# A change to a kernel

A Trainium2 kernel in raw Bass. Each change is traced through the code before it is run; then its result is given, and at the end why.

## The inputs

From the reference program:

~~~python
kernel_name = 'mk_decoder_postln_d1_seqx_r4_19af16'
~~~

The reference program's inputs, by name, type and shape:

~~~text
x: float32 [32, 128, 256]
ctx_2048: float32 [32, 128, 512]
mask_BxS2_fk1: float32 [32, 128]
L0_attn_Wq: float32 [256, 256]
L0_attn_Wk: float32 [256, 256]
L0_attn_Wv: float32 [256, 256]
L0_attn_conv_q: float32 [256, 4]
L0_attn_conv_k: float32 [256, 4]
L0_attn_conv_v: float32 [256, 4]
L0_attn_Wb: float32 [256, 4]
L0_attn_fir_s: float32 [256, 3]
L0_attn_fir_m: float32 [256, 15]
L0_attn_fir_l: float32 [256, 64]
L0_attn_gW1: float32 [5376, 512]
L0_attn_gb1: float32 [512]
L0_attn_gW2: float32 [512, 20]
L0_attn_gb2: float32 [20]
L0_attn_log_tau: float32 [4]
L0_attn_eps_logit: float32 [4, 5]
L0_attn_norm_w: float32 [64]
L0_attn_Wo: float32 [256, 256]
L0_xattn_W_src: float32 [512, 512]
L0_xattn_b_src: float32 [512]
L0_xattn_W_tgt: float32 [256, 256]
L0_xattn_b_tgt: float32 [256]
L0_xattn_W_out: float32 [256, 512]
L0_xattn_b_out: float32 [256]
L0_ffn_w_router: float32 [8, 256]
L0_ffn_wg: float32 [8, 256, 352]
L0_ffn_wu: float32 [8, 256, 352]
L0_ffn_wd: float32 [8, 352, 256]
L0_ffn_wg_s: float32 [256, 352]
L0_ffn_wu_s: float32 [256, 352]
L0_ffn_wd_s: float32 [352, 256]
~~~

## The kernel

This version passes the check below. Parts that the changes do not touch are left out, as marked.

~~~python
import math
import concourse.bass as bass
from concourse import mybir
from contextlib import ExitStack, contextmanager
B, L, D = 32, 128, 256
H, DV = 4, 64
NP = 5
TAPS = 4
FIRS = (3, 15, 64)
CTX = 512
XH, XD = 8, 32
GH = 512
NE, EH = 8, 352
KD = D // 128
BLK = 512
BB = BLK // L
NBLK = B * L // BLK
CB = 32
# ... lines 19 to 23 left out
SLOT_TILES = 2 * B + NE
# ... lines 25 to 53 left out
    last = count // 2 - 1
# ... lines 55 to 57 left out
def wide(ap, shape, axis):
    return ap.unsqueeze(axis).broadcast_to(shape)
def staged_pair_loop(eng, count, *stages):
    most = max(lag for _, lag in stages)
    fill = most + most % 2 + 2
    def turn(n):
        for step, lag in stages:
            if 0 <= n - lag < count:
                step((n - lag) // 2, (n - lag) % 2)
    for n in range(fill):
        turn(n)
    with eng.Fori(fill // 2, count // 2) as j:
        for u in range(2):
            for step, lag in stages:
                step(j + (u - lag) // 2, (u - lag) % 2)
    for n in range(count, count + most):
        turn(n)
# ... lines 75 to 77 left out
    last = max(lag for _, _, lag in steps)
# ... lines 79 to 116 left out
def build_constants(nc, M):
    with signals(nc) as signal, ExitStack() as ctx:
# ... lines 119 to 126 left out
        block = ctx.enter_context(nc.Block())
        @block.sync
        def _(sp):
            sp.dma_start(logtau[:, :], M.log_tau.partition_broadcast(128)).then_inc(loaded, 16)
            sp.dma_start(epsl[:, :, :], M.eps_logit.partition_broadcast(128)).then_inc(loaded, 16)
            sp.dma_start(M.gb2[:, :], M.gb2_dram.partition_broadcast(128)).then_inc(loaded, 16)
            sp.dma_start(norm_w[0:DV, :], M.norm_w_dram).then_inc(loaded, 16)
            sp.dma_start(norm_w[DV:128, :], M.norm_w_dram).then_inc(loaded, 16)
            sp.dma_start(M.wo[:, :, :], M.wo_dram.rearrange("(k p) n -> p k n", p=128)).then_inc(loaded, 16)
            sp.dma_start(M.gw2[:, :, :], M.gw2_dram.rearrange("(k p) n -> p k n", p=128)).then_inc(loaded, 16)
            sp.dma_start(M.gb1[:, :], M.gb1_dram).then_inc(loaded, 16)
            sp.dma_start(M.stat_scale[:, :], M.stat_scale_dram).then_inc(loaded, 16)
            sp.wait_ge(loaded, 144)
        @block.gpsimd
        def _(pool):
            pool.memset(M.ident[:, :], 0.0).then_inc(zeroed, 1)
            pool.memset(M.causal[:, :], 1.0).then_inc(zeroed, 1)
            pool.memset(M.minus_half[:, :], -0.5)
            pool.memset(M.plus_half[:, :], 0.5)
            pool.memset(M.euler[:, :], 2.718281828459045)
            pool.wait_ge(zeroed, 2)
            pool.affine_select(out=M.ident[:, :], in_=M.ident[:, :], compare_op=ALU.not_equal, fill=1.0,
                               base=0, pattern=[[-1, 128]], channel_multiplier=1)
            pool.affine_select(out=M.causal[:, :], in_=M.causal[:, :], compare_op=ALU.is_ge, fill=0.0,
                               base=0, pattern=[[1, 128]], channel_multiplier=-1)
        @block.scalar
        def _(act):
            act.wait_ge(loaded, 144)
            act.activation(softp[:, 0, :], logtau[:, :], ACT.Abs).then_inc(act_step, 1)
            act.wait_ge(act_step, 1)
            act.activation(softp[:, 1, :], softp[:, 0, :], ACT.Exp, scale=-1.0).then_inc(act_step, 1)
            act.wait_ge(act_step, 2)
            act.activation(softp[:, 2, :], softp[:, 1, :], ACT.Ln, bias=1.0).then_inc(act_step, 1)
            act.activation(epsl[:, :, :], epsl[:, :, :], ACT.Exp, scale=-1.0).then_inc(act_step, 1)
        @block.vector
        def _(dve):
            steps = [0]
            def link(ins):
                steps[0] += 1
                ins.then_inc(dve_step, 1)
                dve.wait_ge(dve_step, steps[0])
            dve.wait_ge(loaded, 144)
            for k in range(KD):
                link(dve.tensor_scalar(M.wo[:, k, :], M.wo[:, k, :], norm_w[:, 0:1], None, ALU.mult))
            dve.wait_ge(act_step, 4)
            link(dve.tensor_scalar(logtau[:, :], logtau[:, :], 0.0, 0.5, ALU.max, ALU.add))
            link(dve.tensor_tensor(logtau[:, :], logtau[:, :], softp[:, 2, :], ALU.add))
            link(dve.reciprocal(M.inv_tau[:, :], logtau[:, :]))
            link(dve.tensor_scalar(epsl[:, :, :], epsl[:, :, :], 1.0, None, ALU.add))
            link(dve.reciprocal(epsl[:, :, :], epsl[:, :, :]))
            link(dve.tensor_scalar(M.floor[:, :, :], epsl[:, :, :], 0.2, None, ALU.mult))
            link(dve.tensor_reduce(M.keep[:, :], M.floor[:, :, :], AX.X, ALU.add))
            link(dve.tensor_scalar(M.keep[:, :], M.keep[:, :], -1.0, 1.0, ALU.mult, ALU.add))
def project(nc, M):
# ... lines 181 to 183 left out
    with signals(nc) as signal, ExitStack() as ctx:
        def sb(name, shape):
            return ctx.enter_context(nc.sbuf_tensor(name, shape, fp32))
# ... lines 187 to 228 left out
        block = ctx.enter_context(nc.Block())
# ... lines 230 to 232 left out
        def _(sp):
            for i, w in enumerate((M.wq_dram, M.wk_dram, M.wv_dram)):
                sp.dma_start(wqkv[:, i, :, :], w.rearrange("(k p) n -> p k n", p=128)).then_inc(weights_in, 16)
            for i, w in enumerate((M.conv_q_dram, M.conv_k_dram, M.conv_v_dram)):
                sp.dma_start(taps[:, i, :, :], w.rearrange("(k p) n -> p k n", p=128)).then_inc(weights_in, 16)
            sp.dma_start(wb[:, :, :], M.wb_dram.rearrange("(k p) n -> p k n", p=128)).then_inc(weights_in, 16)
            def load_x(j, u):
                sp.wait_ge(small_done[u], j)
                sp.dma_start(xT[:, u, :, :],
                             M.xT_dram[:, bass.ds((2 * j + u) * BLK, BLK)].rearrange("(k p) n -> p k n", p=128)
                             ).then_inc(xT_in[u], 16)
                sp.wait_ge(gate_step, 2 * j + u)
                sp.dma_start(gpart[:, u, :, :], M.gw1s_dram[:, bass.ds((2 * j + u) * GPART, GPART), :]
                             ).then_inc(gate_in[u], 16)
            pair_loop(sp, NBLK, load_x)
        @block.tensor
        def _(pe):
# ... lines 250 to 258 left out
            def derived(j, u):
# ... lines 260 to 273 left out
                for g in range(BB // 2):
                    pe.wait_ge(v_kept, 2 * n + g)
                    for q in (2 * g, 2 * g + 1):
                        for t in range(KD):
                            at = (q % 2) * D + t * 128
# ... lines 279 to 282 left out
                    for q in (2 * g, 2 * g + 1):
                        for h in range(H):
                            rows = slice((h % 2) * DV, (h % 2) * DV + DV)
                            at = (2 * (q % 2) + h // 2) * L
# ... lines 287 to 293 left out
        def _(act):
# ... lines 295 to 302 left out
            def silu(j, u, m):
# ... lines 304 to 347 left out
        def _(dve):
# ... lines 349 to 371 left out
            def decays(j, u):
# ... lines 373 to 385 left out
                dve.tensor_tensor(M.beta_r[:, here, :], tanh_b[:, u, :, :], ssq[:, u, :, H:2 * H],
                                  ALU.mult).then_inc(decay_step, 1)
                dve.wait_ge(decay_step, 3 * n + 2)
                dve.tensor_tensor(M.decay[:, here, :], M.beta_r[:, here, :], ssq[:, u, :, H:2 * H],
                                  ALU.mult).then_inc(decay_step, 1)
                dve.wait_ge(decay_step, 3 * n + 3)
                dve.tensor_scalar(neg_decay[:, u, :, :], M.decay[:, here, :], -1.0, None,
                                  ALU.mult).then_inc(decay_done, 1)
                dve.wait_ge(decay_done, n + 1)
                dve.wait_ge(nd_stored[u], 16 * (NC + 1) * j)
                for q in range(BB):
                    dve.wait_ge(gram_done[u], 2 * j + q // 2 + 1)
                    dve.tensor_tensor(ndG[:, u, q, :, :].rearrange("p (a b) t -> p b a t", b=2),
# ... lines 399 to 402 left out
                                      ALU.mult).then_inc(nd_done, 1)
            skewed_pair_loop(dve, NBLK, convolutions, decays)
        @block.gpsimd
        def _(pool):
            def square_qk(j, u):
                n = 2 * j + u
                pool.wait_ge(small_done[u], j)
                for t in range(2 * KD):
                    pool.wait_ge(silu_done, NT * n + t + 1)
                    pool.tensor_tensor(squares[:, u, t, :], qkv[:, u, t, :], qkv[:, u, t, :],
                                       ALU.mult).then_inc(squares_done, 1)
# ... lines 414 to 428 left out
            done = NBLK + 1
            for half in (4, 2, 1):
                pool.wait_ge(gate_step, done)
# ... lines 432 to 434 left out
            pool.wait_ge(gate_step, done)
            pool.tensor_scalar(M.gw1s[:, :], gsum[:, 0, :], M.stat_scale[:, 0:1], None, ALU.mult)
def invert_and_filter(nc, M):
    NFIR = len(FIRS)
    with signals(nc) as signal, ExitStack() as ctx:
        def sb(name, shape):
            return ctx.enter_context(nc.sbuf_tensor(name, shape, fp32))
# ... lines 442 to 461 left out
        block = ctx.enter_context(nc.Block())
        @block.sync
        def _(sp):
            sp.dma_start(nd[:, :, :, :], M.nd_dram.rearrange("b h (c i) j -> (b h) c i j", i=CB)).then_inc(nd_in, 16)
            sp.wait_ge(blank, 2)
            def load(j, u):
                n = 2 * j + u
                for w in range(2):
                    sp.wait_ge(half_done[w], n)
                    block_of = bass.ds(2 * n + w, 1)
                    sp.dma_start(toep[SHORT:REACH, w, 0:2, :, :].rearrange("p f t c -> p (f t c)"),
                                 M.fir_dram[block_of, SHORT:REACH, 0:2 * QUART * TC].rearrange("k p n -> p (k n)")).then_inc(toep_in[w], 16)
                    sp.dma_start(toep[:, w, 2, :, :].rearrange("p t c -> p (t c)"),
                                 M.fir_dram[block_of, :, 2 * QUART * TC:3 * QUART * TC].rearrange("k p n -> p (k n)")).then_inc(toep_in[w], 16)
# ... lines 476 to 498 left out
        def _(pool):
            pool.memset(toep[:, :, :, :, :], 0.0).then_inc(blank, 1)
            pool.memset(window[:, :, :, :, :], 0.0).then_inc(blank, 1)
        @block.tensor
        def _(pe):
            def filters(j, u):
                n = 2 * j + u
                pe.wait_ge(window_in[u], 16 * NQ * (j + 1))
                pe.wait_ge(fir_kept[u], PIECES * j)
                for w in range(2):
                    pe.wait_ge(toep_in[w], 32 * (n + 1))
                    for c in range(TC):
                        mm = pe.matmul(psum[0:NFIR * QUART, u, TC * w + c, :], toep[:, w, :, :, c].rearrange("p f t -> p (f t)"),
                                       window[:, u, :, :, TC * w + c].rearrange("p q b -> p (q b)"), start=True, stop=True)
                    mm.then_inc(half_done[w], 1)
            pair_loop(pe, NFC, filters)
        @block.scalar
        def _(act):
            def keep(j, u):
                n = 2 * j + u
                act.wait_ge(half_done[1], n + 1)
                for q in range(NQ):
                    for f in range(NFIR):
                        act.activation(M.filtered[q * QUART:(q + 1) * QUART, f, bass.ds(n, 1), :, :].rearrange("p k b c -> p (k b) c"),
                                       psum[f * QUART:(f + 1) * QUART, u, :, q * B:(q + 1) * B].rearrange("p c b -> p b c"),
                                       ACT.Copy).then_inc(fir_kept[u], 1)
            pair_loop(act, NFC, keep)
        @block.vector
        def _(dve):
# ... lines 528 to 534 left out
            for i in range(1, CB):
                for g in range(2):
# ... lines 537 to 540 left out
                    dve.tensor_tensor(p, inv[:, blocks, 0:i, 0:i], wide(nd[:, blocks, i, 0:i], [128, 2, i, i], 2),
                                      ALU.mult).then_inc(inv_mul[g], 1)
# ... lines 543 to 547 left out
def mix_paths(nc, M):
    P, W, PW = 2, DV * H, 2 * DV * H
    PAIRS = B // P
    with signals(nc) as signal, ExitStack() as ctx:
        def sb(name, shape):
            return ctx.enter_context(nc.sbuf_tensor(name, shape, fp32))
# ... lines 554 to 634 left out
        block = ctx.enter_context(nc.Block())
# ... lines 636 to 676 left out
        def _(pe):
            def scores(j, u):
# ... lines 679 to 681 left out
                for t in range(P):
                    for h in range(H):
                        rows = slice((h % 2) * DV, (h % 2) * DV + DV)
                        at = (2 * t + h // 2) * L
# ... lines 686 to 689 left out
            def cross_blocks(j, u):
# ... lines 691 to 695 left out
                for t in range(P):
                    for h in range(H):
                        at = h * (L - CB)
# ... lines 699 to 701 left out
            def solve_rows(c):
                rows = slice(c * CB, c * CB + CB)
                def step(j, u):
# ... lines 705 to 711 left out
                    for t in range(P):
                        for h in range(H):
                            at = t * W + h * DV
# ... lines 715 to 718 left out
            def delta_rows(j, u):
# ... lines 720 to 722 left out
                for t in range(P):
                    for h in range(H):
                        at = t * W + h * DV
# ... lines 726 to 734 left out
            def hidden_x(m):
                def step(j, u):
# ... lines 737 to 743 left out
                    at = (m % 2) * P * L
# ... lines 745 to 749 left out
            def hidden_stats(g):
                def step(j, u):
# ... lines 752 to 754 left out
                    for m in (2 * g, 2 * g + 1):
                        at = (m % 2) * P * L
# ... lines 757 to 768 left out
            def mixedT(j, u):
# ... lines 770 to 772 left out
                for t in range(P):
                    for k in range(KD):
                        at = k * P * L + t * L
# ... lines 776 to 791 left out
        def _(act):
# ... lines 793 to 831 left out
            def gelu(g):
                def step(j, u):
# ... lines 834 to 836 left out
                    for m in (2 * g, 2 * g + 1):
                        at = (m % 2) * P * L
# ... lines 839 to 868 left out
        def _(dve):
            def heads(ap):
                return ap.rearrange("p (h d) -> p h d", d=DV)
            def mask_scores(j, u):
# ... lines 873 to 875 left out
                dve.tensor_tensor(att[:, :, :, :].rearrange("p u (a b) t -> p b (u a) t", b=2),
                                  psum[:, EVEN:ODD + 1, :].rearrange("p b (a t) -> p b a t", t=L),
                                  wide(wide(M.causal[:, :], [128, 2 * P, L], 1), [128, 2, 2 * P, L], 1),
                                  ALU.mult).then_inc(masked, 1)
            def scale_delta(j, u):
# ... lines 881 to 884 left out
                dve.tensor_tensor(heads(delta[:, u, :, :].rearrange("p b w -> p (b w)")), heads(psum[:, DELTA, :]),
                                  wide(M.rq[:, pairs(j, u), :].rearrange("p b h -> p (b h)"), [128, P * H, DV], 2),
                                  ALU.mult).then_inc(delta_kept, 1)
# ... lines 888 to 909 left out
            def shift_logits(j, u):
                i = 2 * j + u
                dve.wait_ge(logits_mm, i + 1)
                dve.tensor_tensor(lg[:, :, :, :].rearrange("p b h f -> p b (h f)"),
                                  psum[:, LOGITS, 0:P * H * NP].rearrange("p (b n) -> p b n", b=P),
                                  wide(M.gb2[:, :], [128, P, H * NP], 1), ALU.add).then_inc(logits_step, 1)
                dve.wait_ge(logits_step, 3 * i + 1)
                dve.tensor_tensor(lg[:, :, :, :], lg[:, :, :, :],
                                  wide(wide(M.inv_tau[:, :], [128, H, NP], 2), [128, P, H, NP], 1),
                                  ALU.mult).then_inc(logits_step, 1)
# ... lines 920 to 924 left out
            def probabilities(j, u):
# ... lines 926 to 931 left out
                dve.tensor_tensor(hsum[:, 3, :, :], hsum[:, 2, :, :], wide(M.keep[:, :], [128, P, H], 1),
                                  ALU.mult).then_inc(probs_step, 1)
                dve.wait_ge(probs_step, 4 * i + 3)
                dve.tensor_tensor(ex[:, :, :, :], ex[:, :, :, :], wide(hsum[:, 3, :, :], [128, P, NP, H], 2),
                                  ALU.mult).then_inc(probs_step, 1)
# ... lines 937 to 951 left out
            def mix_norm(j, u):
# ... lines 953 to 957 left out
                dve.tensor_scalar(mean_sq[:, 1, :], mean_sq[:, 0, :], 1.0 / DV, 1e-5, ALU.mult, ALU.add).then_inc(mean_made, 1)
            def scale_mix(j, u):
# ... lines 960 to 962 left out
                dve.tensor_tensor(own, own, wide(mix_r[:, :], [128, P * H, DV], 2), ALU.mult).then_inc(mix_scaled, 1)
# ... lines 964 to 980 left out
            def ln_shift(j, u):
# ... lines 982 to 984 left out
                dve.scalar_tensor_tensor(out=ln_s[:, :], in0=mv[:, :, 0], scalar=-1.0, in1=ln_r[:, :], op0=ALU.mult,
                                         op1=ALU.mult).then_inc(shift_made, 1)
# ... lines 987 to 1032 left out
def attend(nc, M):
    SCALE = 1.0 / math.sqrt(XD)
    NK = CTX // 128
    with signals(nc) as signal, ExitStack() as ctx:
        def sb(name, shape):
            return ctx.enter_context(nc.sbuf_tensor(name, shape, fp32))
# ... lines 1039 to 1063 left out
        upd = sb("update", [128, 2, D])
        updT = sb("updateT", [128, 2, KD, L])
        y = sb("residual2", [128, 2, D])
        x2 = sb("x2_tile", [128, 2, D])
# ... lines 1068 to 1101 left out
        block = ctx.enter_context(nc.Block())
        NF, NB = 3, 7
        @block.sync
        def _(sp):
# ... lines 1106 to 1114 left out
            def load(j, u):
                n = 2 * j + u
                if not is_first(j):
                    sp.wait_ge(front_mm[u], NF * j - 1)
                sp.wait_ge(queries_kept[u], j)
                sp.wait_ge(mask_made[u], j)
                sp.wait_ge(val_done[u], j)
                sp.dma_start(mcol[:, u, :], M.mask_col_dram[bass.ds(n * L, L), :]).then_inc(loaded[u], 16)
                sp.dma_start(mrow[:, u, :], M.mask_dram[bass.ds(n, 1), :].rearrange("b t -> (b t)").partition_broadcast(128)
                             ).then_inc(loaded[u], 16)
                sp.dma_start(cT[:, u, :, :], M.ctxT_dram[:, bass.ds(n * L, L)].rearrange("(k p) n -> p k n", p=128)
                             ).then_inc(loaded[u], 16)
            def store(j, u):
                n = 2 * j + u
                sp.wait_ge(back_ev[u], NB * j + 6)
                sp.dma_start(M.x2T_dram[:, bass.ds(n * L, L)].rearrange("(k p) n -> p k n", p=128), x2T[:, u, :, :]
                             ).then_inc(x2T_stored[u], 16)
                sp.wait_ge(x2_kept[u], j + 1)
                sp.dma_start(M.x2_dram[n * L:n * L + L, :], M.x2[:, n, :]).then_inc(x2_stored, 16)
# ... lines 1134 to 1155 left out
        def _(pe):
# ... lines 1157 to 1184 left out
            def scores(j, u):
                pe.wait_ge(queries_kept[u], j + 1)
                pe.wait_ge(scores_ev[1 - u], j + u)
                for h in range(XH):
                    rows = slice((h % 4) * XD, (h % 4) * XD + XD)
                    at = (h // 4) * 2 * L
# ... lines 1191 to 1275 left out
        def _(dve):
            dve.memset(val[:, :, :, XD:XD + 1], 1.0).then_inc(ones_set, 1)
            dve.wait_ge(weights_in, 8 * 16)
            def masks(j, u):
                dve.wait_ge(loaded[u], 48 * (j + 1))
                dve.tensor_scalar(shut[:, u, :], mrow[:, u, :], 0.0, -1e30, ALU.is_equal, ALU.mult).then_inc(mask_made[u], 1)
# ... lines 1282 to 1302 left out
            def scale_scores(j, u):
# ... lines 1304 to 1307 left out
                dve.scalar_tensor_tensor(out=sc[:, u, :, :],
                                         in0=spsum[:, :, :].rearrange("p b (a t) -> p (b a) t", t=2 * L)[:, :, 0:L],
                                         scalar=SCALE, in1=wide(shut[:, u, :], [128, XH, L], 1),
                                         op0=ALU.mult, op1=ALU.add).then_inc(scores_ev[u], 1)
# ... lines 1312 to 1316 left out
            def divide(j, u):
# ... lines 1318 to 1321 left out
                dve.tensor_tensor(upd[:, u, :].rearrange("p (h d) -> p h d", d=XD), av[:, :, 0:XD],
                                  wide(den[:, u, :], [128, XH, XD], 2), ALU.mult).then_inc(back_ev[u], 1)
# ... lines 1324 to 1334 left out
            def normalize(j, u):
                dve.wait_ge(power_done[u], j + 1)
                dve.wait_ge(x2_kept[u], j)
                dve.tensor_scalar(x2[:, u, :], y[:, u, :], mv[:, u, 0:1], bn[:, u, 0:1], ALU.subtract,
                                  ALU.mult).then_inc(x2_done[u], 1)
# ... lines 1340 to 1350 left out
        def _(pool):
            pool.wait_ge(weights_in, 8 * 16)
            def bias_x1(j, u):
                pool.wait_ge(x1_copied[u], j + 1)
                pool.wait_ge(front_ev[u], NF * j)
                pool.tensor_tensor(x1b[:, u, :], x1[:, u, :], b_out[:, :], ALU.add).then_inc(x1_biased[u], 1)
            def shift(j, u):
                pool.wait_ge(max_done[u], j + 1)
                pool.tensor_tensor(sc[:, u, :, :], sc[:, u, :, :], wide(mx[:, u, :], [128, XH, L], 2),
                                   ALU.subtract).then_inc(shifted[u], 1)
            def power(j, u):
                pool.wait_ge(power_asked[u], j + 1)
                pool.tensor_tensor(bn[:, u, 0:1], mv[:, u, 1:2], M.minus_half[:, 0:1], ALU.pow).then_inc(power_done[u], 1)
            overlapped_pairs(pool, B, (power, 0, 1), (shift, 0, 0), (power, 1, 1), (shift, 1, 0),
                             (bias_x1, 0, -1), (bias_x1, 1, -1))
class SharedExpert:
    GATE, UP, DOWN = 0, 1, 4
    def __init__(self, nc, M, signal, ctx, name, first):
        def sb(what, shape):
            return ctx.enter_context(nc.sbuf_tensor(f"{name}_{what}", shape, fp32))
        self.M, self.first = M, first
# ... lines 1372 to 1381 left out
    def load(self, sp, i):
        if i >= 2:
            sp.wait_ge(self.chunk_mm, HT * (i - 1))
        at = (self.first + i) * BLK
        sp.dma_start(self.x2T[:, i % 2, :, :], self.M.x2T_dram[:, at:at + BLK].rearrange("(k p) n -> p k n", p=128)
                     ).then_inc(self.x2T_in[i % 2], 16)
# ... lines 1388 to 1398 left out
    def silu(self, act, i, t):
# ... lines 1400 to 1405 left out
    def hidden(self, dve, i, t):
# ... lines 1407 to 1410 left out
        dve.tensor_tensor(self.hidT[rows, i % 2, t, :], self.psum[rows, 2 * (c % 2) + self.UP, :],
                          self.gate[rows, c % 2, :], ALU.mult).then_inc(self.hid_done, 1)
    def down(self, pe, i):
        pe.wait_ge(self.hid_done, HT * (i + 1))
        for g in range(2):
            if i >= 1:
                pe.wait_ge(self.base_done, 2 * i + g - 1)
            for q in (2 * g, 2 * g + 1):
                at = (q % 2) * D
                for t in range(HT):
                    mm = pe.matmul(self.psum[:, self.DOWN + g, at:at + D], self.hidT[0:HR[t], i % 2, t, q * L:q * L + L],
                                   self.M.wd[0:HR[t], NE, t, :], start=(t == 0), stop=(t == HT - 1))
            mm.then_inc(self.down_mm, 1)
    def add(self, dve, i, g):
        b = BB * (self.first + i) + 2 * g
        dve.wait_ge(self.down_mm, 2 * i + g + 1)
        dve.tensor_tensor(self.M.base[:, b:b + 2, :], self.psum[:, self.DOWN + g, :].rearrange("p (q c) -> p q c", c=D),
                          self.M.x2[:, b:b + 2, :], ALU.add).then_inc(self.base_done, 1)
def route(nc, M):
    with signals(nc) as signal, ExitStack() as ctx:
        def sb(name, shape, dt=fp32):
            return ctx.enter_context(nc.sbuf_tensor(name, shape, dt))
        SET = 8
        SETS = 2 * B // SET
        share = SharedExpert(nc, M, signal, ctx, "early", 0)
        ones = sb("ones", [128, 128])
        before = sb("before", [128, 128])
        rank8 = sb("rank8", [128, NE])
        slots = sb("slots", [128, SLOT_TILES])
# ... lines 1440 to 1452 left out
        cnt = sb("counts", [128, NE])
        cnti = sb("counts_int", [128, NE], mybir.dt.int32)
        ends = [sb(f"ends{i}", [128, NE]) for i in range(2)]
        nt = sb("tiles_of", [128, NE])
        posf = sb("posf", [128, B])
# ... lines 1458 to 1464 stand in the diff
        in_row = sb("choice_in_row", [128, 2, SET, L])
        in_unit = sb("token_in_unit", [128, 4, SET, SLOT_TILES])
        counts_psum = ctx.enter_context(nc.psum_tensor("counts_psum", [128, 2, B * NE], fp32))
        table = ctx.enter_context(nc.psum_tensor("table_psum", [128, SLOT_TILES], fp32))
        prefix, totals = counts_psum[:, 0, :], counts_psum[:, 1, :]
# ... lines 1470 to 1474 left out
        counted = signal("counted")
        placed = signal("placed")
        unit_step = signal("token_unit_step")
        unit_made = signal("token_unit_made")
        row_made = signal("choice_row_made")
        table_mm = signal("table_mm")
        block = ctx.enter_context(nc.Block())
        @block.sync
        def _(sp):
            for i in range(EARLY):
                share.load(sp, i)
        @block.tensor
        def _(pe):
# ... lines 1488 to 1493 left out
            def slot_table(c):
                pe.wait_ge(row_made, c + 1)
                pe.wait_ge(unit_made, c + 1)
                for n in range(SET):
                    mm = pe.matmul(table[:, :], in_row[:, c % 2, n, :], in_unit[:, c % 4, n, :],
                                   start=(c == 0 and n == 0), stop=(c == SETS - 1 and n == SET - 1))
# ... lines 1500 to 1521 left out
        def _(act):
            for i in range(EARLY):
                for t in range(HT):
                    share.silu(act, i, t)
                if i == 1:
                    act.wait_ge(asked, 1)
                    act.activation(exps[:, :, :], diff[:, :, :], ACT.Exp).then_inc(answered, 1)
                    act.activation(pr[:, 1, :], d2[:, :], ACT.Exp).then_inc(answered, 1)
        @block.vector
        def _(dve):
            steps = [0]
            def link(ins):
                steps[0] += 1
                ins.then_inc(dve_step, 1)
                dve.wait_ge(dve_step, steps[0])
# ... lines 1537 to 1581 left out
            for i in range(2):
                link(dve.tensor_tensor(tie[:, :, :], hot[i][:, :, :], start[:, :, :], ALU.mult))
                link(dve.tensor_reduce(posf[:, :], tie[:, :, :], AX.X, ALU.add))
                dve.tensor_copy(M.place[:, i, :], posf[:, :]).then_inc(placed, 1)
                dve.wait_ge(placed, i + 1)
            link(dve.tensor_scalar(part[0][:, :, :], M.place[:, :, :], L - 1, None, ALU.bitwise_and))
            link(dve.tensor_scalar(part[1][:, :, :], M.place[:, :, :], 7, None, ALU.logical_shift_right))
            link(dve.tensor_copy(unitf[:, :], part[1][:, :, :].rearrange("p i b -> p (i b)")))
            link(dve.tensor_copy(rowf[:, :], part[0][:, :, :].rearrange("p i b -> p (i b)")))
            def rows_of(c):
                shape = [128, SET, SLOT_TILES]
                if c >= 4:
                    dve.wait_ge(table_mm, c - 3)
                dve.tensor_tensor(in_unit[:, c % 4, :, :], wide(unitf[:, SET * c:SET * c + SET], shape, 2),
                                  wide(slots[:, :], shape, 1), ALU.is_equal).then_inc(unit_step, 1)
                if c >= 2:
                    dve.wait_ge(table_mm, c - 1)
                dve.tensor_tensor(in_row[:, c % 2, :, :], wide(rowf[:, SET * c:SET * c + SET], [128, SET, L], 2),
                                  wide(lane[:, :], [128, SET, L], 1), ALU.is_equal).then_inc(row_made, 1)
# ... lines 1601 to 1617 left out
            link(dve.tensor_tensor(past[:, :, :], wide(slots[:, :], [128, SLOT_TILES, NE], 2),
                                   wide(end[:, :], [128, SLOT_TILES, NE], 1), ALU.is_ge))
            link(dve.tensor_reduce(ef[:, :], past[:, :, :], AX.X, ALU.add))
            link(dve.tensor_scalar(ef[:, :], ef[:, :], float(NE - 1), None, ALU.min))
            link(dve.tensor_copy(M.expert_of[:, :], ef[:, :]))
# ... lines 1623 to 1632 left out
            link(dve.tensor_tensor(pr[:, 1, :], pr[:, 1, :], pr[:, 0, :], ALU.mult))
            link(dve.tensor_tensor(rsum[:, :], pr[:, 0, :], pr[:, 1, :], ALU.add))
            link(dve.tensor_scalar(rsum[:, :], rsum[:, :], 1e-20, None, ALU.add))
            share.hidden(dve, 3, 2)
            link(dve.reciprocal(rsum[:, :], rsum[:, :]))
# ... lines 1638 to 1644 stand in the diff
        def _(pool):
            pool.memset(ones[:, :], 1.0).then_inc(made, 1)
            pool.memset(before[:, :], 1.0).then_inc(made, 1)
            pool.iota(rank8[:, :], pattern=[[-1, NE]], base=NE, channel_multiplier=0,
# ... lines 1649 to 1657 stand in the diff
                               base=0, pattern=[[1, 128]], channel_multiplier=-1).then_inc(made, 1)
            for c in range(SETS):
# ... lines 1660 to 1666 stand in the diff
            return ctx.enter_context(nc.sbuf_tensor(name, shape, fp32))
        def pair(name):
            return [signal(f"{name}{u}") for u in range(2)]
        rows = sb("unit_rows", [128, 2, D])
        rowsT = sb("rowsT", [128, 2, KD, L])
# ... lines 1672 to 1674 left out
        done = sb("unit_out", [128, 2, D])
# ... lines 1676 to 1683 left out
        hidT_mm = pair("unit_hidT_mm")
        hidT_done = pair("unit_hidT_done")
        down_mm = pair("unit_down_mm")
        down_done = pair("unit_down_done")
        stored = pair("unit_stored")
# ... lines 1689 to 1701 stand in the diff
            def choose(what):
                def step(j, u):
                    chosen[what] = pe.value_load(M.expert_of[0:1, bass.ds(2 * j + u, 1)], min_val=0, max_val=NE - 1)
                return step
            def turn_rows(j, u):
# ... lines 1707 to 1711 left out
            def gate_up(j, u):
                pe.wait_ge(rowsT_done[u], j + 1)
                pe.wait_ge(hid_done[u], j)
                for bank, w in ((GATE, M.wg), (UP, M.wu)):
                    for k in range(KD):
                        mm = pe.matmul(psum[:, u, bank, 0:EH], rowsT[:, u, k, :],
                                       w[:, bass.ds(chosen["gate_up"], 1), k, :].rearrange("p e n -> p (e n)"),
# ... lines 1719 to 1726 left out
            def down(j, u):
                pe.wait_ge(hidT_done[u], j + 1)
                pe.wait_ge(down_done[u], j)
                for t in range(HT):
                    mm = pe.matmul(psum[:, u, DOWN, 0:D], hidT[0:HR[t], u, t, :],
                                   M.wd[0:HR[t], bass.ds(chosen["down"], 1), t, :].rearrange("p e n -> p (e n)"),
                                   start=(t == 0), stop=(t == HT - 1))
                mm.then_inc(down_mm[u], 1)
            staged_pair_loop(pe, SLOT_TILES, (choose("down"), 3), (choose("gate_up"), 1), (down, 3), (turn_hidden, 2),
                             (gate_up, 1), (turn_rows, 0))
        @block.scalar
        def _(act):
            def copy_rows(j, u):
# ... lines 1740 to 1743 left out
            def silu(j, u):
# ... lines 1745 to 1747 left out
            def copy_hidden(j, u):
                act.wait_ge(hidT_mm[u], j + 1)
                act.wait_ge(down_mm[u], j)
                act.activation(hidT[:, u, 0:HT - 1, :], psum[:, u, TURN, 0:(HT - 1) * L].rearrange("p (k t) -> p k t", t=L),
# ... lines 1752 to 1763 stand in the diff
                dve.wait_ge(gate_done[u], j + 1)
                dve.wait_ge(hidT_mm[u], j)
                dve.tensor_tensor(hid[:, u, :], psum[:, u, UP, 0:EH], gate[:, u, :], ALU.mult).then_inc(hid_done[u], 1)
            def copy_out(j, u):
                dve.wait_ge(down_mm[u], j + 1)
                dve.wait_ge(stored[u], 16 * j)
                dve.tensor_copy(done[:, u, :], psum[:, u, DOWN, 0:D]).then_inc(down_done[u], 1)
            staged_pair_loop(dve, SLOT_TILES, (multiply, 1), (copy_out, 2))
# ... lines 1772 to 1777 stand in the diff
            return ctx.enter_context(nc.sbuf_tensor(name, shape, fp32))
        share = SharedExpert(nc, M, signal, ctx, "late", EARLY)
        got = sb("gathered", [128, NBUF, 2, D])
        bn = sb("ln_stats3", [128, B, 6])
# ... lines 1782 to 1785 left out
        gathered = [signal(f"gathered{i}") for i in range(NBUF)]
        summed = signal("summed")
# ... lines 1788 to 1791 left out
        normed = signal("normed")
        out_stored = signal("out_stored")
        block = ctx.enter_context(nc.Block())
        @block.tensor
        def _(pe):
            for i in range(LATE):
                share.chunk(pe, i, 0)
                if i > 0:
                    share.down(pe, i - 1)
                share.chunk(pe, i, 1)
                share.chunk(pe, i, 2)
            share.down(pe, LATE - 1)
        @block.gpsimd
        def _(pool):
            def power(q):
                cols = slice(G * q, G * q + G)
# ... lines 1808 to 1830 stand in the diff
            for i in range(LATE):
                for t in range(HT):
                    share.silu(act, i, t)
            for b in range(B):
                act.wait_ge(shift_done, b // G + 1)
                act.activation(M.x2[:, b, :], M.x2[:, b, :], ACT.Identity, scale=rstd[:, b:b + 1],
                               bias=shift[:, b:b + 1]).then_inc(normed, 1)
        @block.vector
        def _(dve):
            count = [0]
            def link(ins):
                count[0] += 1
                ins.then_inc(steps, 1)
# ... lines 1844 to 1850 stand in the diff
                                             op1=ALU.add).then_inc(summed, 1)
                    dve.wait_ge(summed, 2 * b + i + 1)
                link(dve.bn_stats(bn[:, b, :], M.x2[:, b, :]))
                link(dve.bn_aggr(mv[:, b, :], bn[:, b, :]))
            def ask_power(q):
                cols = slice(G * q, G * q + G)
                dve.tensor_scalar(var[:, cols], mv[:, cols, 1], 1e-5, None, ALU.add).then_inc(var_done, 1)
            def shifts(q):
                cols = slice(G * q, G * q + G)
                dve.wait_ge(rstd_done, q + 1)
                dve.scalar_tensor_tensor(out=shift[:, cols], in0=mv[:, cols, 0], scalar=-1.0, in1=rstd[:, cols],
                                         op0=ALU.mult, op1=ALU.mult).then_inc(shift_done, 1)
            for b in range(B):
                sum_rows(b)
                if b % G == G - 1:
                    ask_power(b // G)
                    if b // G >= 2:
                        shifts(b // G - 2)
                i, at = divmod(b - 1, 6)
                if b >= 1 and at == 0 and i < LATE:
                    share.hidden(dve, i, 0)
                if b >= 1 and at == 1 and 1 <= i <= LATE:
                    share.add(dve, i - 1, 0)
                    share.add(dve, i - 1, 1)
                if b >= 1 and at == 2 and i < LATE:
                    share.hidden(dve, i, 1)
                if b >= 1 and at == 4 and i < LATE:
                    share.hidden(dve, i, 2)
            shifts(B // G - 2)
            shifts(B // G - 1)
def program(nc, M, out):
    with ExitStack() as ctx:
        def sb(name, shape, dt=fp32):
            return ctx.enter_context(nc.sbuf_tensor(name, shape, dt))
        M.value = sb("value", [128, NFC, B, FC])
        M.ident = sb("ident", [128, 128])
        M.minus_half = sb("minus_half", [128, 1])
        with ExitStack() as mixing:
            def mix(name, shape):
                return mixing.enter_context(nc.sbuf_tensor(name, shape, fp32))
# ... lines 1891 to 1907 left out
            M.filtered = mix("filtered", [128, len(FIRS), NFC, B, FC])
            invert_and_filter(nc, M)
            mix_paths(nc, M)
        M.logits = sb("router_logits", [128, B, NE])
        M.weight = sb("expert_weight", [128, B, 2])
# ... lines 1913 to 1918 stand in the diff
        M.wd = sb("wd", [128, NE + 1, HT, D])
        attend(nc, M)
        M.base = M.value[:, :, :, :].rearrange("p k b c -> p (k b c)").rearrange("p (b d) -> p b d", d=D)
        route(nc, M)
        experts(nc, M)
        combine(nc, M, out)
def kernel(**inputs):
# ... lines 1926 to 1930 left out
    tokens = B * L
    x = a["x"].reshape(tokens, D)
# ... lines 1933 to 1940 left out
    arrays = dict(
        x=x, xT=x.T, ctxT=a["ctx_2048"].reshape(tokens, CTX).T, mask=a["mask_BxS2_fk1"],
# ... lines 1943 to 1949 left out
        b_key=f["xattn_b_src"][0:D].reshape(KD, 128).T, mask_col=a["mask_BxS2_fk1"].reshape(tokens, 1),
# ... lines 1951 to 1954 left out
    M = Memory()
    given = {}
    ap = {}
    for name, v in arrays.items():
        v = np.ascontiguousarray(v)
        given[f"in_{name}"] = v
        ap[name] = nc.dram_tensor(f"in_{name}", v.shape, mybir.dt.from_np(v.dtype), kind="ExternalInput").ap()
    M.x_dram, M.xT_dram, M.ctxT_dram, M.mask_dram = ap["x"], ap["xT"], ap["ctxT"], ap["mask"]
    M.mask_col_dram, M.b_key_dram = ap["mask_col"], ap["b_key"]
    M.wq_dram, M.wk_dram, M.wv_dram, M.wb_dram = ap["wq"], ap["wk"], ap["wv"], ap["wb"]
    M.conv_q_dram, M.conv_k_dram, M.conv_v_dram = ap["conv_q"], ap["conv_k"], ap["conv_v"]
    M.fir_dram, M.gw1_dram, M.gw1s_dram, M.gb1_dram = ap["fir"], ap["gw1"], ap["gw1s"], ap["gb1"]
    M.gw2_dram, M.gb2_dram, M.log_tau, M.eps_logit = ap["gw2"], ap["gb2"], ap["log_tau"], ap["eps_logit"]
    M.norm_w_dram, M.wo_dram, M.stat_scale_dram = ap["norm_w"], ap["wo"], ap["stat_scale"]
    M.w_srcT_dram, M.b_src_dram, M.w_tgtT_dram, M.b_tgt_dram = ap["w_srcT"], ap["b_src"], ap["w_tgtT"], ap["b_tgt"]
    M.w_outT_dram, M.b_out_dram, M.w_routerT_dram = ap["w_outT"], ap["b_out"], ap["w_routerT"]
    M.wg_dram, M.wu_dram, M.wd_dram = ap["wg"], ap["wu"], ap["wd"]
    M.wg_s_dram, M.wu_s_dram, M.wd_s_dram = ap["wg_s"], ap["wu_s"], ap["wd_s"]
    M.qT_dram = nc.dram_tensor("qT", [D, tokens], fp32).ap()
    M.kT_dram = nc.dram_tensor("kT", [D, tokens], fp32).ap()
    M.nd_dram = nc.dram_tensor("nd", [B, H, L, CB], fp32).ap()
    M.ndg_dram = nc.dram_tensor("ndg", [B, L, H * L], fp32).ap()
# ... lines 1977 to 1983 stand in the diff
    return r.results[0]["out"].reshape(B, L, D)
~~~

## The check

Each version is built for the chip and then run in the instruction-level simulator with its race detector on. The run must end, and the outputs must be finite and agree with the reference within bounds. A version can fail by a data race, a semaphore race, a deadlock, NaN or inf, wrong values, a read of memory that it has not written, or a refusal by the build. The simulator fills memory that was never written with NaN and refuses most reads of bytes that still belong to an earlier tile. The race detector takes semaphore waits and drains, with what follows from them, as order. Queue order serves between TensorE's matmuls and transposes, except in the row-tile case below; on another engine it does not order a compute instruction's write after an earlier compute instruction's read, whatever the distance. It also counts as data races, when nothing orders them, two engines on one PSUM bank and 32-partition quadrant, reads included; two matmuls from different row tiles of one tiling mode into one bank and quadrant; and two Pool instructions in which different Q7 cores both read or both write the same 16 partitions, the cores being counted from each operand's start partition. A wait on an engine's compute instruction covers its earlier compute instructions. Most reads of SBUF or PSUM bytes last written under another tensor's name are refused, padding included.

## Change 1, to the kernel above

~~~diff
--- before.py
+++ after.py
@@ -1458,7 +1458,8 @@
         past = sb("past", [128, SLOT_TILES, NE])
         ef = sb("expert_f", [128, SLOT_TILES])
         lane = sb("lane", [128, L])
-        token = sb("token", [128, B])
+        spare = sb("spare_row_of_slot", [128, SLOT_TILES])
+        choice = sb("choice", [128, 2, B])
         part = [sb(f"{what}_int", [128, 2, B], mybir.dt.uint32) for what in ("row", "unit")]
         rowf = sb("row_of_choice", [128, 2 * B])
         unitf = sb("unit_of_choice", [128, 2 * B])
@@ -1638,7 +1639,13 @@
             for i in range(2):
                 link(dve.tensor_tensor(M.weight[:, :, i], pr[:, i, :], rsum[:, :], ALU.mult))
             dve.wait_ge(table_mm, SETS)
-            link(dve.tensor_copy(M.token_of[:, :], table[:, :]))
+            link(dve.scalar_tensor_tensor(out=ef[:, :], in0=table[:, :], scalar=0.0, in1=spare[:, :], op0=ALU.is_equal,
+                                          op1=ALU.mult))
+            link(dve.tensor_tensor(ef[:, :], ef[:, :], table[:, :], ALU.add))
+            link(dve.tensor_copy(M.choice_of[:, :], ef[:, :]))
+            link(dve.tensor_scalar(ef[:, :], table[:, :], -1.0, 0.0, ALU.add, ALU.max))
+            link(dve.tensor_copy(M.token_of[:, :], ef[:, :]))
+            link(dve.tensor_scalar(M.token_of[:, :], M.token_of[:, :], 1, None, ALU.logical_shift_right))
             share.add(dve, EARLY - 1, 0)
             share.add(dve, EARLY - 1, 1)
         @block.gpsimd
@@ -1649,9 +1656,11 @@
                       allow_small_or_imprecise_dtypes=True)
             pool.iota(slots[:, :], pattern=[[1, SLOT_TILES]], base=0, channel_multiplier=0,
                       allow_small_or_imprecise_dtypes=True)
+            pool.iota(spare[:, :], pattern=[[L, SLOT_TILES]], base=1 + 2 * B * L, channel_multiplier=1,
+                      allow_small_or_imprecise_dtypes=True)
             pool.iota(lane[:, :], pattern=[[1, L]], base=0, channel_multiplier=0,
                       allow_small_or_imprecise_dtypes=True)
-            pool.iota(token[:, :], pattern=[[L, B]], base=0, channel_multiplier=1,
+            pool.iota(choice[:, :, :], pattern=[[1, 2], [2 * L, B]], base=1, channel_multiplier=2,
                       allow_small_or_imprecise_dtypes=True).then_inc(made, 1)
             pool.wait_ge(made, 3)
             pool.affine_select(out=before[:, :], in_=before[:, :], compare_op=ALU.is_gt, fill=0.0,
@@ -1660,7 +1669,7 @@
                 sets = in_unit[:, c % 4, :, :]
                 at = SET * c % B
                 pool.wait_ge(unit_step, c + 1)
-                pool.tensor_tensor(sets, sets, wide(token[:, at:at + SET], [128, SET, SLOT_TILES], 2), ALU.mult).then_inc(unit_made, 1)
+                pool.tensor_tensor(sets, sets, wide(choice[:, SET * c // B, at:at + SET], [128, SET, SLOT_TILES], 2), ALU.mult).then_inc(unit_made, 1)
 def experts(nc, M):
     with signals(nc) as signal, ExitStack() as ctx:
         def sb(name, shape):
@@ -1689,13 +1698,26 @@
         block = ctx.enter_context(nc.Block())
         @block.gpsimd
         def _(pool):
-            for n in range(SLOT_TILES):
+            def gather(n):
                 u = n % 2
                 if n >= 2:
                     pool.wait_ge(turned[u], n // 2)
                 pool.indirect_dma_start(out=rows[:, u, :], out_offset=None, in_=M.x2_dram[:, :],
                                         in_offset=bass.IndirectOffsetOnAxis(ap=M.token_of[:, n:n + 1], axis=0)
                                         ).then_inc(rows_in[u], 16)
+            def scatter(n):
+                u = n % 2
+                pool.wait_ge(down_done[u], n // 2 + 1)
+                pool.indirect_dma_start(out=M.outs_dram[:, :],
+                                        out_offset=bass.IndirectOffsetOnAxis(ap=M.choice_of[:, n:n + 1], axis=0),
+                                        in_=done[:, u, :], in_offset=None).then_inc(stored[u], 16)
+            for n in range(-2, SLOT_TILES + 3):
+                if n >= 3:
+                    scatter(n - 3)
+                if n + 2 < SLOT_TILES:
+                    gather(n + 2)
+            for u in range(2):
+                pool.wait_ge(stored[u], 16 * (SLOT_TILES // 2))
         @block.tensor
         def _(pe):
             chosen = {}
@@ -1752,12 +1774,7 @@
                                ACT.Copy)
                 act.activation(hidT[0:HR[-1], u, HT - 1, :], psum[0:HR[-1], u, TURN, (HT - 1) * L:HT * L],
                                ACT.Copy).then_inc(hidT_done[u], 1)
-            def store(j, u):
-                act.wait_ge(down_done[u], j + 1)
-                act.dma_start(M.outs_dram[bass.ds((2 * j + u) * L, L), :], done[:, u, :]).then_inc(stored[u], 16)
-            staged_pair_loop(act, SLOT_TILES, (copy_hidden, 2), (silu, 1), (copy_rows, 0), (store, 3))
-            for u in range(2):
-                act.wait_ge(stored[u], 16 * (SLOT_TILES // 2))
+            staged_pair_loop(act, SLOT_TILES, (copy_hidden, 2), (silu, 1), (copy_rows, 0))
         @block.vector
         def _(dve):
             def multiply(j, u):
@@ -1772,6 +1789,7 @@
 def combine(nc, M, out):
     NBUF = 8
     G = 4
+    AFTER = 5 * G
     LATE = SHARED - EARLY
     with signals(nc) as signal, ExitStack() as ctx:
         def sb(name, shape):
@@ -1808,23 +1826,27 @@
                 pool.wait_ge(var_done, q + 1)
                 pool.tensor_tensor(rstd[:, cols], var[:, cols], M.minus_half[:, 0:1].broadcast_to([128, G]), ALU.pow
                                    ).then_inc(rstd_done, 1)
+            for q in range(B // G):
+                power(q)
+        @block.sync
+        def _(sp):
+            share.load(sp, 0)
+            share.load(sp, 1)
+            def store(b):
+                sp.wait_ge(normed, b + 1)
+                sp.dma_start(out[b * L:b * L + L, :], M.x2[:, b, :]).then_inc(out_stored, 16)
             for b in range(B):
                 if b >= NBUF:
-                    pool.wait_ge(summed, 2 * (b - NBUF + 1))
-                for i in range(2):
-                    pool.indirect_dma_start(out=got[:, b % NBUF, i, :], out_offset=None, in_=M.outs_dram[:, :],
-                                            in_offset=bass.IndirectOffsetOnAxis(ap=M.place[:, i, b:b + 1], axis=0)
-                                            ).then_inc(gathered[b % NBUF], 16)
-                if b % G == G - 1 and b >= 2 * G - 1:
-                    power(b // G - 1)
-            power(B // G - 1)
-        @block.sync
-        def _(sp):
-            for i in range(LATE):
-                share.load(sp, i)
-            for b in range(B):
-                sp.wait_ge(normed, b + 1)
-                sp.dma_start(out[b * L:b * L + L, :], M.x2[:, b, :]).then_inc(out_stored, 16)
+                    sp.wait_ge(summed, 2 * (b - NBUF + 1))
+                at = 1 + 2 * L * b
+                sp.dma_start(got[:, b % NBUF, :, :], M.outs_dram[at:at + 2 * L, :].rearrange("(t i) c -> t i c", i=2)
+                             ).then_inc(gathered[b % NBUF], 16)
+                if b % 6 == 1 and 2 <= b // 6 < LATE:
+                    share.load(sp, b // 6)
+                if b >= AFTER:
+                    store(b - AFTER)
+            for b in range(B - AFTER, B):
+                store(b)
             sp.wait_ge(out_stored, 16 * B)
         @block.scalar
         def _(act):
@@ -1844,7 +1866,7 @@
                 dve.wait_ge(steps, count[0])
             def sum_rows(b):
                 r = b % NBUF
-                dve.wait_ge(gathered[r], 32 * (b // NBUF + 1))
+                dve.wait_ge(gathered[r], 16 * (b // NBUF + 1))
                 for i in range(2):
                     dve.scalar_tensor_tensor(out=M.x2[:, b, :] if i else M.base[:, b, :], in0=got[:, r, i, :],
                                              scalar=M.weight[:, b, i:i + 1], in1=M.base[:, b, :], op0=ALU.mult,
@@ -1913,6 +1935,7 @@
         M.place = sb("row_of_token", [128, 2, B], mybir.dt.uint32)
         M.expert_of = sb("expert_of_unit", [128, SLOT_TILES], mybir.dt.uint32)
         M.token_of = sb("token_of_slot", [128, SLOT_TILES], mybir.dt.uint32)
+        M.choice_of = sb("choice_of_slot", [128, SLOT_TILES], mybir.dt.uint32)
         M.x2 = sb("x2", [128, B, D])
         M.wg = sb("wg", [128, NE + 1, KD, EH])
         M.wu = sb("wu", [128, NE + 1, KD, EH])
@@ -1977,7 +2000,7 @@
     M.inv_dram = nc.dram_tensor("inv", [B, H, L, CB], fp32).ap()
     M.x2T_dram = nc.dram_tensor("x2T", [D, tokens], fp32).ap()
     M.x2_dram = nc.dram_tensor("x2_rows", [tokens, D], fp32).ap()
-    M.outs_dram = nc.dram_tensor("outs", [SLOT_TILES * L, D], fp32).ap()
+    M.outs_dram = nc.dram_tensor("outs", [1 + 2 * tokens + SLOT_TILES * L, D], fp32).ap()
     out = nc.dram_tensor("out", [tokens, D], fp32, kind="ExternalOutput").ap()
     program(nc, M, out)
     r = run_bass_kernel_spmd(nc, [given], core_ids=[0])
~~~

### Trace

1. Hunks in order.
 - `route` buffers: `token` goes; `spare` [128,72] and `choice` [128,2,32] come.
 - DVE tail: one copy from `table` becomes six linked instructions through `ef` into `M.choice_of` and `M.token_of`.
 - Pool: an iota for `spare`, another for `choice`, and a new operand in the `in_unit` product.
 - `experts` Pool: gathers plus indirect scatters of `done` to `outs_dram`, on `stored`. ACT loses its stores and final waits.
 - `combine`: Pool keeps only `power`; SP does direct loads into `got`, late `share.load` calls and delayed stores; `gathered` counts 16 per use.
 - `program`/`kernel`: `M.choice_of` is new; `outs_dram` grows to 1+8192+9216 = 17409 rows.

2. Does `choice` hold what the later code decodes? `pattern=[[1, 2], [2 * L, B]], base=1, channel_multiplier=2` gives 1 + i + 256b + 2p. The last value is 1+1+7936+254 = 8192. The product reads `choice[:, SET * c // B, at:at + SET]`: c=0 gives i=0, b 0..7; c=3 gives i=0, b 24..31; c=4 gives i=1, b 0..7; c=7 gives i=1, b 24..31. `unitf` is flattened "p i b", so columns 8c..8c+7 are the same choices. The two agree.

3. Who orders the new iotas? The `choice` iota increments `made` to 3, and `pool.wait_ge(made, 3)` stands before any product. The `spare` iota is earlier on Pool. DVE reads `spare` after `dve.wait_ge(table_mm, SETS)`; that matmul waited on `unit_made`, a later Pool instruction, so the chain covers `spare`. Every operand starts at partition 0, so each Q7 core keeps to its own partitions.

4. Decode on DVE. An occupied slot holds a single choice v in 1..8192, a free one 0; both are exact in fp32.
 - `scalar_tensor_tensor` yields (v==0)·spare, and the add gives v or spare. Only `table` lies in PSUM, so the one-PSUM-input rule of the Trainium skill's PSUM page holds.
 - `spare` is 8193 + 128n + p, at most 8193+9088+127 = 17408, the last row of 17409.
 - `-1.0, 0.0, ALU.add, ALU.max` gives v-1 = 2·token + i, or 0; the uint32 shift by 1 gives the token, 4095 at most. The same op on uint32 data appears in the printed `part[1]` line.
 - Could `ef` be reused too soon? Its prior reader, the copy to `M.expert_of`, is linked, and every new step is linked too. The in-place shift of `token_of` follows its linked copy.
 - Can PE touch the table's bank during the three reads? The table matmuls have ended by the wait; the printed `down` targets the shared expert's own `psum`, a different tensor.

5. Does the unrolled Pool loop in `experts` deadlock? Trips n=-2,-1 issue gathers 0 and 1. n=0 issues gather(2) after `turned[0]` ≥ 1; n=1 gather(3); n=2 gather(4). n=3 runs scatter(0), waiting `down_done[0]` ≥ 1, then gather(5). PE turn 3 runs down(0) before turn_rows(3), and gather(3) is already out. DVE turn 2 does multiply(1), then copy_out(0), so PE turn 3 finds the hidden tile it needs.
 Middle, n=30: scatter(27) needs PE turn 30, whose rows came from trip 28. down(27) needs copy_out(25), which needs scatter(23), issued at trip 26. No cycle.
 End: gather(71) at n=69, scatter(71) at n=74, the last value of `range(-2, SLOT_TILES + 3)`. Each `stored[u]` reaches 16·36 = 576, the final wait.

6. Can two DMAs feed one semaphore at once? scatter(n+2) waits for copy_out(n+2), which waits `stored[u]` ≥ 16·j, with scatter(n) landed. The same wait protects `done[:, u, :]` from being overwritten. gather(n+2) waits for the turn of n, after `rows_in[u]`. Both close.

7. Do scatters collide in DRAM? scatter(n) and scatter(n+1) may be in flight together. Choice rows are unique since each choice has one slot; spare rows differ by slot. Within one DMA all 128 indices are also distinct, which the DMA page's warning about repeated scatter indices asks for. By actual addresses there is no overlap. Whether a dynamic write is judged more coarsely is not shown.

8. ACT without `store`: most lag 2, fill 4, `Fori(2, 36)`, tail n=72,73. In the loop copy_hidden takes 2..69, and the tail finishes 70,71. The removed final waits reappear on Pool, so all outputs land before the block ends.

9. Are the rows read in `combine` written? `at = 1 + 2*L*b` spans 256 rows; b=31 reads 7937..8192. Every choice is placed, so rows 1..8192 are written. "(t i) c -> t i c" puts choice i of token t in `got[:, r, i, :]`, matching `M.weight[:, b, i:i + 1]`. Row 0 and spare rows are never read. `M.place` loses this reader, harmlessly.

10. `got` reuse: at b=8 SP waits `summed` ≥ 2, at b=31 ≥ 48, both sums of tile b-8. DVE waits `gathered[r]` ≥ 16·(b//8+1), one DMA of 16 per use, each serialised by the `summed` wait.

11. Can SP's in-order waits deadlock? The printed `share.hidden(dve, 3, 2)` beside `share.add(dve, EARLY - 1, 0)` suggests EARLY = 4, so LATE = 4 for eight blocks. load(2) comes at SP b=13, load(3) at b=19.
 load(2) waits `chunk_mm` ≥ 3; chunk c=2 needs c=0's banks, freed by hidden(0,0) at DVE b=1. DVE wants block 2 at b=13, and got(13) preceded load(2). load(3) waits ≥ 6; c=5 needs hidden c=3, DVE b=7. DVE wants block 3 at b=19.

12. The tight one is store(0) at SP b=20. ACT runs every silu before any norm, so `normed` ≥ 1 needs silu(3,2), c=11. With buffers alternating by c%2 it needs hidden c=9, `share.hidden(dve, 3, 0)` at DVE b=19. down(2) before it on PE needs hidden c=8 (b=17) and `base_done` ≥ 4, add(1) at b=14. All need `got` only up to 19, issued before store(0). hidden(3,1), at b=21, would block SP, but it is c=10, the other parity. The waits in `chunk` and `silu` are left out, so this rests on the printed c%2 indexing.
 store(11) at b=31 needs `shifts(2)`, DVE b=19. Closed.

13. Pool `power(q)` waits `var_done` q+1 in order; shifts(0) at DVE b=11 needs only power(0). The last stores follow the final shifts, and `out_stored` reaches 512.

14. Space: `route` gains 288+256-128 = 416 B plus 288 B kept through later stages. The total cannot be formed from the printed lines; growth is small.

15. Weighing: no printed line yields a fault. The riskiest new accesses are the overlapping scatters, closed by the distinct `choice`/`spare` rows, and the SP wait in store(0), closed by `AFTER = 5 * G` putting got(19) and load(3) ahead of it. The forecast is a pass, with residual risk in unseen waits and in how indirect writes are judged.

Verdict before the run: it passes the check (chance of passing: 83 in 100).

### Result

The version passed the check. It also gave the right result on a Trainium2 chip.

## Why change 1 passed

A near version failed with a data race:

~~~text
RaceCondition: Single-core race (core 0)
WRITE(outs) without proper synchronization with prior op WRITE(outs) that updates unit_stored0 to 544, but this WRITE only waited on unit_stored0 >= 528 since its last clear or decrement (40 increments before that are not counted). Both are SDMA packets (numbered per (queue, engine) ring, over the whole run, in the order their producers registered them): prior is packet #137 on SWDGE queue 0 (qPoolDynamic) engine 15; current is packets on SWDGE queue 0 (qPoolDynamic) engines 0,1,2,3,4,5,6,7,8,9,10,11,12,13,14,15 (#139 on engine 0): one is a single packet on engine 15 and the other is sprayed o [cut]
[cut]
~~~

From that version to this one:

~~~diff
--- before.py
+++ after.py
@@ -1459,4 +1459,5 @@
         ef = sb("expert_f", [128, SLOT_TILES])
         lane = sb("lane", [128, L])
+        spare = sb("spare_row_of_slot", [128, SLOT_TILES])
         choice = sb("choice", [128, 2, B])
         part = [sb(f"{what}_int", [128, 2, B], mybir.dt.uint32) for what in ("row", "unit")]
@@ -1639,5 +1640,8 @@
                 link(dve.tensor_tensor(M.weight[:, :, i], pr[:, i, :], rsum[:, :], ALU.mult))
             dve.wait_ge(table_mm, SETS)
-            link(dve.tensor_copy(M.choice_of[:, :], table[:, :]))
+            link(dve.scalar_tensor_tensor(out=ef[:, :], in0=table[:, :], scalar=0.0, in1=spare[:, :], op0=ALU.is_equal,
+                                          op1=ALU.mult))
+            link(dve.tensor_tensor(ef[:, :], ef[:, :], table[:, :], ALU.add))
+            link(dve.tensor_copy(M.choice_of[:, :], ef[:, :]))
             link(dve.tensor_scalar(ef[:, :], table[:, :], -1.0, 0.0, ALU.add, ALU.max))
             link(dve.tensor_copy(M.token_of[:, :], ef[:, :]))
@@ -1652,4 +1656,6 @@
                       allow_small_or_imprecise_dtypes=True)
             pool.iota(slots[:, :], pattern=[[1, SLOT_TILES]], base=0, channel_multiplier=0,
+                      allow_small_or_imprecise_dtypes=True)
+            pool.iota(spare[:, :], pattern=[[L, SLOT_TILES]], base=1 + 2 * B * L, channel_multiplier=1,
                       allow_small_or_imprecise_dtypes=True)
             pool.iota(lane[:, :], pattern=[[1, L]], base=0, channel_multiplier=0,
@@ -1995,5 +2001,5 @@
     M.x2T_dram = nc.dram_tensor("x2T", [D, tokens], fp32).ap()
     M.x2_dram = nc.dram_tensor("x2_rows", [tokens, D], fp32).ap()
-    M.outs_dram = nc.dram_tensor("outs", [1 + 2 * tokens, D], fp32).ap()
+    M.outs_dram = nc.dram_tensor("outs", [1 + 2 * tokens + SLOT_TILES * L, D], fp32).ap()
     out = nc.dram_tensor("out", [tokens, D], fp32, kind="ExternalOutput").ap()
     program(nc, M, out)
~~~

The likeliest break is overlap between scatters that are in flight together. Scatter(n) waits on `down_done[u]`. Through DVE's waits on `stored` that covers scatter(n-2), but no wait covers scatter(n-1). Every row index must therefore differ between neighbours.

The lines that keep this right are the `spare` iota, with `base=1 + 2 * B * L` and `channel_multiplier=1`, and the `ALU.is_equal` / `ALU.mult` step. An occupied slot writes its own row among 1..8192, and a free slot writes its own row among 8193..17408. The enlarged `outs_dram` of 17409 rows holds both ranges.

In the near version `M.choice_of` was copied straight from `table`, so every free slot wrote row 0. Its message names two writes to `outs`. The prior one takes `unit_stored0` to 544 = 16·34, which is scatter(66). The current one had only waited for 528 = 16·33, so it is likely scatter(67), whose DVE chain passed copy_out(66) and its wait for 528. The order of the two was equally loose there; only the shared row 0 made it a race.

The rule comes from the message and from the DMA page: two DMAs on one queue that write the same bytes are not ordered by the queue, and the page names the completion semaphore as the ordering a kernel author has. That page also asks for unique destination indices within one scatter, which the spare rows give too.

The trace in hindsight. Step 7 decided it, on the values worked out in steps 2 and 4: choices 1..8192, spare rows up to 17408 and 17409 rows in all.

The result settles step 7's doubt about how indirect writes are judged: this version's scatters passed, so distinct rows sufficed for the check. It also settles the SP queue's waits in steps 11 and 12, which rested on left-out lines of `chunk` and `silu` and on EARLY = 4 inferred from `share.hidden(dve, 3, 2)`. Step 6 leaned on the left-out body of `turn_rows`. The open space total of step 14 is settled by the build.

To carry over. When ordered linear stores become indirect scatters with several in flight, check what index the unused slots carry: each that writes must name its own destination row, within one DMA, as the DMA page asks, and across all DMAs that no semaphore orders.
